# A change to a kernel

A Trainium2 kernel in Tile. Each change is traced through the code before it is run; then its result is given, and at the end why.

## The inputs

From the reference program:

~~~python
kernel_name = 'mk_macaron_d1_jaxref_r4_f4f024'
~~~

The reference program's inputs, by name, type and shape:

~~~text
L0_attn_x: float32 [4, 2048, 256]
L0_attn_ln1_w: float32 [256]
L0_attn_qw: float32 [256, 256]
L0_attn_kw: float32 [256, 256]
L0_attn_vw: float32 [256, 256]
L0_attn_bw: float32 [256, 8]
L0_attn_aw: float32 [256, 8]
L0_attn_A_log: float32 [8]
L0_attn_dt_bias: float32 [8]
L0_attn_gw: float32 [256, 256]
L0_attn_onorm_w: float32 [32]
L0_attn_ow: float32 [256, 256]
L0_attn_ln2_w: float32 [256]
L0_attn_fcw: float32 [256, 1024]
L0_attn_pw: float32 [1024, 256]
L0_ffn_router_w: float32 [8, 256]
L0_ffn_wg: float32 [8, 256, 1024]
L0_ffn_wu: float32 [8, 256, 1024]
L0_ffn_wd: float32 [8, 1024, 256]
~~~

## The kernel

This version passes the check below. Parts that the changes do not touch are left out, as marked.

~~~python
from contextlib import ExitStack
import numpy as np
import concourse.bass as bass
import concourse.tile as tile
from concourse import mybir
from concourse._compat import with_exitstack
F32 = mybir.dt.float32
BF16 = mybir.dt.bfloat16
I32 = mybir.dt.int32
AF = mybir.ActivationFunctionType
ALU = mybir.AluOpType
AX = mybir.AxisListType
PSUM = bass.MemoryType.PSUM
DRAM = bass.MemoryType.DRAM
P = 128
B = 4
C = 32
GC = 4
D = 256
H = 8
HD = 32
E = 8
FF = 1024
LN_EPS = 1e-5
RMS_EPS = 1e-6
RSQRT_MAGIC = float(0x5F3759DF)
_COLS = {}
_W = 0
for _n, _w in (
    ("ident", P), ("blk", P), ("after", P), ("upto", P), ("prior", P), ("mle", C), ("eye", C), ("rev8", E),
    ("before", P), ("iota", P), ("below", C),
):
    _COLS[_n] = (_W, _W + _w)
    _W += _w
_KEPT = _COLS["before"][0]
_PLACE = _W
_PLACES = 64
_FIND = _W + 4 * _PLACES
_STEPS = 60
_FINDS = 2 * P + E + _STEPS
def constants():
    p = np.arange(P)
    b, t = p // C, p % C
    same = b[:, None] == b[None, :]
    c = {
        "ident": np.eye(P),
        "blk": same,
        "before": same & (t[:, None] < t[None, :]),
# ... lines 49 to 66 left out
    steps = [k << b for b in range(28, -1, -2) for k in range(4)]
    find = (
        p[:, None] // k == p[None, :] // k, p[:, None] < p[None, :], p[:, None] == k * np.arange(E),
        np.broadcast_to(np.array(steps, np.int32).view(np.float32), (P, _STEPS)),
    )
    out[:, _FIND:] = np.concatenate(find, axis=1)
    return out
def bc(ap, axes, shape):
    for a in axes:
        ap = ap.unsqueeze(a)
    return ap.to_broadcast(list(shape))
@with_exitstack
def macaron_kernel(
    ctx: ExitStack,
    tc: tile.TileContext,
    x, ln1_w, qw, kw, vw, bw, aw, A_log, dt_bias, gw, onorm_w, ow, ln2_w, fcw, pw,
    router_w, wg, wu, wd, consts, out,
):
    nc = tc.nc
    T = x.shape[1]
    NCH = T // C
    NG = NCH // GC
    N = B * T
    CAP = max(1, int(1.25 * N / E))
    NT = -(-CAP // P)
    HC = NCH // 2
    assert NT * P == CAP and NCH == _PLACES
    xf, outf = (a.rearrange("b t d -> (b t) d") for a in (x, out))
    cpool = ctx.enter_context(tc.tile_pool(name="consts", bufs=1))
    dram = ctx.enter_context(tc.tile_pool(name="scratch", bufs=1, space=DRAM))
    cst = cpool.tile([P, _KEPT], F32, name="cst")
    nc.sync.dma_start(out=cst, in_=consts[:, :_KEPT])
    K = {n: cst[:, lo:hi] for n, (lo, hi) in _COLS.items() if hi <= _KEPT}
    ident = K["ident"]
    before16 = cpool.tile([P, P], BF16, name="before16")
    blk16 = cpool.tile([P, P], BF16, name="blk16")
    iota16 = cpool.tile([P, P], BF16, name="iota16")
    ident16 = cpool.tile([P, P], BF16, name="ident16")
    below16 = cpool.tile([P, C], BF16, name="below16")
    with tc.tile_pool(name="cst_b", bufs=1) as bp:
        brief = bp.tile([P, _W - _KEPT], F32, name="cst_b")
# ... lines 108 to 110 left out
        nc.vector.tensor_copy(blk16, K["blk"])
        nc.vector.tensor_copy(ident16, K["ident"])
    rw = cpool.tile([P, 2, E], F32, name="rw")
    with tc.tile_pool(name="rwp", bufs=1) as rp, tc.tile_pool(name="rwps", bufs=1, space=PSUM) as rps:
        rw_raw = rp.tile([E, D], F32, name="rw_raw")
        nc.sync.dma_start(out=rw_raw, in_=router_w)
        rwt = rps.tile([P, 2, E], F32, name="rwt")
        for k in range(2):
            nc.tensor.transpose(rwt[:, k, :], rw_raw[:, k * P : (k + 1) * P], ident[:E, :E])
        nc.vector.tensor_copy(rw, rwt)
    def rsqrt(pool, y, a, n, tag):
        half = pool.tile([P, n], F32, tag=f"rsq_h{tag}", name="rsq_h")
        w = pool.tile([P, n], F32, tag=f"rsq_w{tag}", name="rsq_w")
        nc.vector.tensor_scalar(y.bitcast(I32), a.bitcast(I32), -0.5, RSQRT_MAGIC, ALU.mult, ALU.add)
        nc.vector.tensor_scalar(half, a, -0.5, None, ALU.mult)
        for _ in range(3):
            nc.vector.tensor_tensor(w, y, y, ALU.mult)
            nc.vector.tensor_tensor(w, w, half, ALU.mult)
            nc.vector.scalar_tensor_tensor(y, w, 1.5, y, ALU.add, ALU.mult)
    def load_group(xt, g, rows):
        for b in range(B):
            r0 = b * T + g * GC * C
            nc.sync.dma_start(
                out=xt[b * C : (b + 1) * C, :, :],
                in_=rows[r0 : r0 + GC * C, :].rearrange("(c t) d -> t c d", t=C),
            )
    def store_group(rows, xt, g):
        for b in range(B):
            r0 = b * T + g * GC * C
            nc.sync.dma_start(
                out=rows[r0 : r0 + GC * C, :].rearrange("(c t) d -> t c d", t=C),
                in_=xt[b * C : (b + 1) * C, :, :],
            )
    def top2(pool, logits, W):
        n = logits.shape[1]
        TE = [P, n, E]
        def t(shape, name):
            return pool.tile(shape, F32, tag=f"t2_{name}", name=name)
# ... lines 149 to 157 left out
        for k in range(2):
# ... lines 159 to 164 left out
            if k == 0:
                nc.vector.scalar_tensor_tensor(pr, ohk, -2.0, pr, ALU.mult, ALU.add)
            oh.append(ohk)
            mk.append(mxk)
        den = t([P, n], "den")
        nc.vector.tensor_tensor(den, mk[0], mk[1], ALU.add)
# ... lines 171 to 176 left out
    def first_norm(brief, W, xn_d):
        MC = 8
        xc, nc_ = (a.rearrange("(p c) d -> p c d", p=P) for a in (xf, xn_d))
        logits = brief.tile([P, NCH, E], F32, name="logits")
        with tc.tile_pool(name="in", bufs=3) as ip, tc.tile_pool(name="in_t", bufs=3, space=PSUM) as tps, tc.tile_pool(
            name="in_l", bufs=2, space=PSUM
        ) as lps:
            some = [MC // 2] * 2
            c0 = 0
            for IC in some + [MC] * ((NCH - 2 * MC) // MC) + some:
                xt = ip.tile([P, MC, D], F32, name="xt_in")[:, :IC, :]
                nc.sync.dma_start(out=xt, in_=xc[:, c0 : c0 + IC, :])
                st = ip.tile([P, MC, 6], F32, name="in_st")
                mv = ip.tile([P, MC, 2], F32, name="in_mv")[:, :IC, :]
# ... lines 191 to 193 left out
                ve = ip.tile([P, MC], F32, name="in_ve")[:, :IC]
                nc.vector.tensor_scalar(ve, mv[:, :, 1], LN_EPS, None, ALU.add)
                r = ip.tile([P, MC], F32, name="in_r")[:, :IC]
                rsqrt(ip, r, ve, IC, "in")
                nm = ip.tile([P, MC], F32, name="in_nm")[:, :IC]
                nc.vector.scalar_tensor_tensor(nm, mv[:, :, 0], -1.0, r, ALU.mult, ALU.mult)
                xn = ip.tile([P, MC, D], F32, name="in_xn")[:, :IC, :]
                for c in range(IC):
                    if c % 2:
                        nc.scalar.activation(
                            xn[:, c, :], xt[:, c, :], AF.Identity, scale=r[:, c : c + 1], bias=nm[:, c : c + 1]
                        )
                    else:
                        nc.vector.tensor_scalar(
                            xn[:, c, :], xt[:, c, :], mv[:, c, 0:1], r[:, c : c + 1], ALU.subtract, ALU.mult
                        )
                nc.sync.dma_start(out=nc_[:, c0 : c0 + IC, :], in_=xn)
                pl = lps.tile([P, MC, E], F32, name="pl_in")[:, :IC, :]
                for c in range(0, IC, 2):
                    tp = tps.tile([P, 2, 2, P], F32, name="tp_in")
                    for i in range(2):
                        for k in range(2):
                            nc.tensor.transpose(tp[:, i, k, :], xn[:, c + i, k * P : (k + 1) * P], ident)
                    xnT = ip.tile([P, 2, 2, P], F32, name="in_xnT")
                    nc.scalar.copy(xnT, tp)
                    for i in range(2):
                        for k in range(2):
                            nc.tensor.matmul(
                                pl[:, c + i, :], xnT[:, i, k, :], rw[:, k, :], start=(k == 0), stop=(k == 1)
                            )
                nc.scalar.copy(logits[:, c0 : c0 + IC, :], pl)
                c0 += IC
                if c0 % (2 * MC) == 0:
# ... lines 227 to 229 left out
    def load_expert(wp, e):
        wg_e = wp.tile([P, 2, FF], F32, name="wg_e")
        wu_e = wp.tile([P, 2, FF], F32, name="wu_e")
        wd_e = wp.tile([P, FF // P, D], F32, name="wd_e")
        behind(nc.sync.dma_start(out=wg_e, in_=wg[e].rearrange("(k p) f -> p k f", p=P)))
        behind(nc.sync.dma_start(out=wu_e, in_=wu[e].rearrange("(k p) f -> p k f", p=P)))
        behind(nc.sync.dma_start(out=wd_e, in_=wd[e].rearrange("(k p) d -> p k d", p=P)))
        return wg_e, wu_e, wd_e
    def route(brief, m, W, wp, ready):
        aM = brief.tile([P, E, NCH], BF16, name=f"aM_{m}")
        bM = brief.tile([P, E, NCH], BF16, name=f"bM_{m}")
        wM = [brief.tile([P, E, NCH], BF16, name=f"wM{k}_{m}") for k in range(3)]
        assert NCH <= 256
        ET = [P, E, NCH]
        by_row = m == 1
        with tc.tile_pool(name=f"route{m}", bufs=1) as rp, tc.tile_pool(
            name=f"route_b{m}", bufs=2
        ) as rb, tc.tile_pool(name=f"route_ps{m}", bufs=1, space=PSUM) as ps, tc.tile_pool(
            name=f"route_pb{m}", bufs=2, space=PSUM
        ) as psb:
            find = rp.tile([P, _FINDS], F32, name="find")
            nc.sync.dma_start(out=find, in_=consts[:, _FIND:])
            expert16 = rp.tile([P, P], BF16, name="expert16")
            nc.vector.tensor_copy(expert16, find[:, :P])
            ahead16 = rp.tile([P, P], BF16, name="ahead16")
            nc.vector.tensor_copy(ahead16, find[:, P : 2 * P])
            first = find[:, 2 * P : 2 * P + E]
            steps = find[:, 2 * P + E :].bitcast(I32)
            ones16 = rp.tile([P, P], BF16, name="ones16")
            nc.vector.memset(ones16, 1.0)
            on = rp.tile([P, 2, E, NCH], F32, name="on")
            nc.gpsimd.memset(on, 1.0)
            nc.gpsimd.memset(on[:, :, :, 0:1], 0.0)
            rest = W
            for k in range(3):
                nc.scalar.copy(wM[k], rest)
                if k < 2:
                    less = rp.tile(ET, F32, name=f"less{k}")
# ... lines 268 to 270 left out
            WL = rp.tile([P, N // 16], F32, name="WL")
            nc.sync.dma_start(out=WL, in_=wl_d.rearrange("e (k p) c -> (e k) (p c)", k=P // E))
            ready.extend(load_expert(wp, e) for e in range(2))
            if by_row:
                for c in range(0, N, N // 8):
                    behind(nc.sync.dma_start(out=x1_d[c : c + N // 8, :], in_=xf[c : c + N // 8, :]))
            tl = rp.tile([P, 1], I32, name="tl")
            nc.vector.memset(tl, 0)
            for n in range(_STEPS // 4):
                cand = rb.tile([P, 4], I32, tag="cand", name="cand")
# ... lines 281 to 283 left out
                cnt = rb.tile([P, 3], F32, tag="cnt", name="cnt")
                for k in range(3):
                    over = rb.tile([P, N // 16], BF16, tag="over", name="over")
# ... lines 287 to 290 left out
                cnt16 = rb.tile([P, 3], BF16, tag="cnt16", name="cnt16")
                nc.vector.tensor_scalar(cnt16, cnt, -256.0, None, ALU.add)
                pc = psb.tile([P, 3], F32, tag="pc", name="pc")
                nc.tensor.matmul(pc, expert16, cnt16, start=True, stop=True)
                nc.vector.scalar_tensor_tensor(
                    cand[:, 1:].bitcast(F32), pc, float(CAP - 256 * P // E), cand[:, 1:].bitcast(F32),
                    ALU.is_ge, ALU.mult,
                )
                tl = rb.tile([P, 1], I32, tag="tl", name="tl")
                nc.vector.tensor_reduce(tl.bitcast(F32), cand.bitcast(F32), AX.X, ALU.max)
            PE3 = [P, 3, E]
            t3 = rp.tile(PE3, BF16, name="t3")
            tf = [rp.tile([P, E], F32, name=f"tf{k}") for k in range(2)]
# ... lines 304 to 308 left out
            p3 = psb.tile(PE3, F32, tag="pc", name="p3")
            nc.tensor.matmul(
                p3.rearrange("p k e -> p (k e)"), ones16, t3.rearrange("p k e -> p (k e)"), start=True, stop=True
            )
            thr = rp.tile([P, E], F32, name="thr")
            nc.vector.tensor_reduce(thr, p3.rearrange("p k e -> p e k"), AX.X, ALU.add)
            above = rp.tile(ET, F32, name="above")
            equal = rp.tile(ET, BF16, name="equal")
            upto = rp.tile([P, 2, E, NCH], F32, name="upto")
            eq_c = rp.tile(ET, F32, name="eq_c")
# ... lines 319 to 321 left out
            if by_row:
                nc.scalar.copy(eq_c, equal)
            else:
                pt = psb.tile(ET, F32, tag="pc", name="pt")
                nc.tensor.matmul(pt.rearrange(flat), blk16, equal.rearrange(flat), start=True, stop=True)
                nc.scalar.copy(eq_c, pt)
            nc.vector.tensor_tensor(above, W, thr_b, ALU.is_gt)
            if not by_row:
                pe = psb.tile(ET, F32, tag="pc", name="pe")
                nc.tensor.matmul(pe.rearrange(flat), before16, equal.rearrange(flat), start=True, stop=True)
            for k, x_ in enumerate((above, eq_c)):
                nc.vector.tensor_tensor_scan(
# ... lines 334 to 336 left out
            last16 = rp.tile([P, E], BF16, name="last16")
            nc.vector.tensor_copy(last16, upto[:, 0, :, NCH - 1])
            last_e = rp.tile([P, E], BF16, name="last_e")
            last = rp.tile([P, E], F32, name="last")
            po = ps.tile(PE3, F32, name="po")
            nc.tensor.matmul(po[:, 0, :], ahead16, last16, start=True, stop=True)
            nc.tensor.matmul(po[:, 1, :], ones16, last16, start=True, stop=True)
            if by_row:
                nc.vector.tensor_copy(last_e, upto[:, 1, :, NCH - 1])
                nc.tensor.matmul(po[:, 2, :], ahead16, last_e, start=True, stop=True)
            else:
                nc.vector.tensor_copy(last, upto[:, 1, :, NCH - 1])
                nc.tensor.matmul(po[:, 2, :], K["prior"], last, start=True, stop=True)
            nc.vector.tensor_tensor(eq_c, upto[:, 1], eq_c, ALU.subtract)
            if not by_row:
                nc.vector.tensor_tensor(eq_c, eq_c, pe, ALU.add)
            off = rp.tile(PE3, F32, name="off")
            nc.vector.tensor_copy(off, po)
            more = rp.tile([P, E], F32, name="more")
            nc.vector.scalar_tensor_tensor(more, off[:, 1], -float(CAP), off[:, 2], ALU.add, ALU.add)
            nc.vector.tensor_tensor(eq_c, eq_c, bc(more, [2], ET), ALU.add)
            kept = rp.tile(ET, F32, name="kept")
            nc.vector.scalar_tensor_tensor(kept, eq_c, 0.0, equal, ALU.is_lt, ALU.mult)
            nc.vector.scalar_tensor_tensor(kept, eq_c, float(CAP + 1), kept, ALU.add, ALU.mult)
            pm = rp.tile(ET, F32, name="pm")
# ... lines 362 to 364 left out
            pmi = rp.tile(ET, I32, name="pmi")
            nc.vector.tensor_scalar(pmi, pm, -1.0, None, ALU.add)
            ai = rp.tile(ET, I32, name="ai")
            nc.vector.tensor_scalar(ai, pmi, P - 1, None, ALU.bitwise_and)
            nc.vector.tensor_copy(aM, ai)
            bi = rp.tile(ET, I32, name="bi")
# ... lines 371 to 373 left out
    def places(rp, m):
        lo = _PLACE + 2 * (m - 1) * NCH
        place = rp.tile([P, 2 * NCH], F32, name="place")
        nc.sync.dma_start(out=place, in_=consts[:, lo : lo + 2 * NCH])
        place16 = rp.tile([P, 2, NCH], BF16, name="place16")
        nc.vector.tensor_copy(place16.rearrange("p a c -> p (a c)"), place)
        return place16
    def experts(m, wp, ready, place16, aM, bM, wM, xn_d, acc):
        with tc.tile_pool(name=f"ex{m}", bufs=2) as ep, tc.tile_pool(name=f"ex_g{m}", bufs=4) as gp, tc.tile_pool(
            name=f"ex_ps{m}", bufs=2, space=PSUM
        ) as ps, tc.tile_pool(name=f"ex_p1{m}", bufs=1, space=PSUM) as ps1:
            for e in range(E):
                wg_e, wu_e, wd_e = ready[e] if e < len(ready) else load_expert(wp, e)
                bb = ep.tile([P, NCH, 5, NT], BF16, name="bb")
                SH = [P, NCH, NT]
                one = ep.tile(SH, BF16, name="one")
                nc.vector.tensor_tensor(
                    one, bc(bM[:, e, :], [2], SH), bc(iota16[:, :NT], [1], SH), ALU.is_equal
                )
                for k, of in enumerate((place16[:, 0], place16[:, 1], *(w[:, e, :] for w in wM))):
                    nc.vector.tensor_tensor(bb[:, :, k, :], one, bc(of, [2], SH), ALU.mult)
                pi = ps1.tile([P, 5, NT], F32, name="pi")
                for hf in range(NCH // HC):
                    oa = ep.tile([P, HC, P], BF16, name="oa")
                    nc.vector.tensor_tensor(
                        oa, bc(aM[:, e, hf * HC : (hf + 1) * HC], [2], [P, HC, P]),
                        bc(iota16, [1], [P, HC, P]), ALU.is_equal,
                    )
                    for c in range(HC):
                        cc = hf * HC + c
                        nc.tensor.matmul(pi, oa[:, c, :], bb[:, cc, :, :], start=(cc == 0), stop=(cc == NCH - 1))
                pis = ep.tile([P, 5, NT], F32, name="pis")
                nc.vector.tensor_copy(pis, pi)
                idx = ep.tile([P, NT], I32, name="idx")
                nc.vector.scalar_tensor_tensor(idx, pis[:, 0, :], float(P), pis[:, 1, :], ALU.mult, ALU.add)
                ws = ep.tile([P, NT], F32, name="ws")
                nc.vector.tensor_tensor(ws, pis[:, 3, :], pis[:, 4, :], ALU.add)
                nc.vector.tensor_tensor(ws, ws, pis[:, 2, :], ALU.add)
                xT = ep.tile([P, 2, CAP], F32, name="xT")
                for t in range(NT):
                    xg = gp.tile([P, D], F32, name="xg")
                    nc.gpsimd.indirect_dma_start(
                        out=xg, out_offset=None, in_=xn_d[:],
                        in_offset=bass.IndirectOffsetOnAxis(ap=idx[:, t : t + 1], axis=0),
                    )
                    tp = ps1.tile([P, 2, P], F32, name="tpx")
                    for k in range(2):
                        nc.tensor.transpose(tp[:, k, :], xg[:, k * P : (k + 1) * P], ident)
                    nc.vector.tensor_copy(xT[:, :, t * P : (t + 1) * P], tp)
                for t0 in range(0, NT, 4):
                    nt = min(4, NT - t0)
                    n = nt * P
                    cols = slice(t0 * P, t0 * P + n)
                    hT = ep.tile([P, FF // P, 4 * P], F32, name="hT")
                    for f in range(FF // P):
                        fs = slice(f * P, (f + 1) * P)
                        pg = ps.tile([P, 4 * P], F32, name="pg")
                        pu = ps.tile([P, 4 * P], F32, name="pu")
                        for k in range(2):
                            nc.tensor.matmul(pg[:, :n], wg_e[:, k, fs], xT[:, k, cols], start=(k == 0), stop=(k == 1))
                        for k in range(2):
                            nc.tensor.matmul(pu[:, :n], wu_e[:, k, fs], xT[:, k, cols], start=(k == 0), stop=(k == 1))
                        sg = ep.tile([P, 4 * P], F32, name="sg")
                        nc.scalar.activation(sg[:, :n], pg[:, :n], AF.Silu)
                        nc.vector.tensor_tensor(hT[:, f, :n], sg[:, :n], pu[:, :n], ALU.mult)
                    for t in range(t0, t0 + nt):
                        po = ps.tile([P, D], F32, name="po")
                        for f in range(FF // P):
                            nc.tensor.matmul(
                                po, hT[:, f, (t - t0) * P : (t - t0 + 1) * P], wd_e[:, f, :],
                                start=(f == 0), stop=(f == FF // P - 1),
                            )
                        eo = gp.tile([P, D], F32, name="eo")
                        nc.scalar.activation(eo, po, AF.Identity, scale=ws[:, t : t + 1])
                        nc.gpsimd.indirect_dma_start(
                            out=acc[:], out_offset=bass.IndirectOffsetOnAxis(ap=idx[:, t : t + 1], axis=0),
                            in_=eo, in_offset=None, compute_op=ALU.add,
                        )
    def attention(x1_d, logits, xn_d, x2_d):
        GH = GC * H
        CH = [P, GC, H]
        CHI = [P, GC, H, C]
        HF = C // 2
        with ExitStack() as st:
            def pool(name, bufs, **kw):
                return st.enter_context(tc.tile_pool(name=f"at_{name}", bufs=bufs, **kw))
            wp, p1, p2, p3, p4 = pool("w", 1), pool("1", 1), pool("2", 2), pool("3", 3), pool("4", 4)
            p5, p6 = pool("5", 5), pool("6", 6)
            pv = pool("v", 12)
            pj = pool("pj", 2, space=PSUM)
            tpp = pool("tp", 2, space=PSUM)
            mp = pool("m", 2, space=PSUM)
            chp = pool("ch", 2, space=PSUM)
            wk = wp.tile([P, 2, 4 * D], F32, name="wk")
# ... lines 468 to 471 left out
            wba = wp.tile([P, 2, 2 * H], F32, name="wba")
            for j, w in enumerate((bw, aw)):
                nc.sync.dma_start(out=wba[:, :, j * H : (j + 1) * H], in_=w.rearrange("(k p) f -> p k f", p=P))
            wo = wp.tile([P, 2, D], F32, name="wo")
            nc.sync.dma_start(out=wo, in_=ow.rearrange("(k p) f -> p k f", p=P))
            wf = wp.tile([P, 2, FF], F32, name="wf")
            nc.sync.dma_start(out=wf, in_=fcw.rearrange("(k p) f -> p k f", p=P))
            wpj = wp.tile([P, FF // P, D], F32, name="wpj")
            nc.sync.dma_start(out=wpj, in_=pw.rearrange("(k p) d -> p k d", p=P))
            n1 = wp.tile([P, 2], F32, name="n1")
            n2 = wp.tile([P, 2], F32, name="n2")
# ... lines 483 to 485 left out
            on = wp.tile([P, 1], F32, name="on")
# ... lines 487 to 493 left out
            nA = wp.tile([P, H], F32, name="nA")
# ... lines 495 to 497 left out
            dtb = wp.tile([P, H], F32, name="dtb")
            nc.sync.dma_start(out=dtb, in_=dt_bias.partition_broadcast(P))
            def by_sequence(out, lhsT, rhs, first):
                for b in range(B):
                    q = slice(b * C, (b + 1) * C)
                    nc.tensor.matmul(
                        out[q], lhsT[q], rhs[q], start=first, stop=True, skip_group_check=True
                    )
            def newton(p, y, a, n, tag):
                w = p.tile([P, n], F32, tag=f"nw_{tag}", name="nw")
                nc.vector.tensor_scalar(y.bitcast(I32), a.bitcast(I32), -0.5, RSQRT_MAGIC, ALU.mult, ALU.add)
                for half, add in ((-3 / 16, 9 / 16), (64 / 9, -10 / 3)):
                    nc.vector.scalar_tensor_tensor(w, y, half, y, ALU.mult, ALU.mult)
                    nc.vector.tensor_tensor(w, w, a, ALU.mult)
                    nc.vector.scalar_tensor_tensor(w if add < 0 else y, w, add, w if add < 0 else y, ALU.add, ALU.mult)
                nc.vector.scalar_tensor_tensor(y, w, 5.0, y, ALU.add, ALU.mult)
            def stats(xt, c, mv):
                sx = p4.tile([P, 6], F32, tag="ln_st", name="ln_st")
                nc.vector.bn_stats(sx, xt[:, c, :])
                nc.vector.bn_aggr(mv[:, c, :], sx)
            def transposed(src, dst):
                tp = tpp.tile([P, 2, P], F32, tag="tp", name="tp")
                for k in range(2):
                    nc.tensor.transpose(tp[:, k, :], src[:, k * P : (k + 1) * P], ident)
                with urgent():
                    nc.scalar.copy(dst, tp)
            def urgent():
                return tc.high_priority(offset=2000)
            def first():
                return tc.high_priority(offset=1000)
            live = {}
            def stage_load(g):
                G = live[g] = {}
                xt = G["xt"] = p5.tile([P, GC, D], F32, tag="xt", name="xt")
                load_group(xt, g, x1_d)
                mv = G["mv"] = p6.tile([P, GC, 2], F32, tag="mv", name="mv")
                yield 0, 6
# ... lines 535 to 537 left out
                vv = p5.tile([P, 2, GC], F32, tag="vv", name="vv")
                r = G["r"] = p6.tile([P, 2, GC], F32, tag="r", name="r")
# ... lines 540 to 542 left out
                nm = G["nm"] = p6.tile([P, GC], F32, tag="nm", name="nm")
                nc.vector.scalar_tensor_tensor(nm, mv[:, :, 0], -1.0, r[:, 0, :], ALU.mult, ALU.mult)
                yield 0, 0.4, False, 1.8
            def stage_proj(g):
                G = live[g]
                xt, mv, r = G["xt"], G["mv"], G["r"]
                kq = G["kq"] = p2.tile([P, GC, 2, H, HD], F32, tag="kq", name="kq")
                ba = G["ba"] = p2.tile([P, GC, 2, H], F32, tag="ba", name="ba")
                vg = G["vg"] = []
                yield 0, 0.2
                for c in range(GC):
                    hh = p3.tile([P, D], F32, tag="hh", name="hh")
# ... lines 555 to 558 left out
                    hT = p3.tile([P, 2, P], F32, tag="hT", name="hT")
                    transposed(hh, hT)
                    yield 0.25, 0.7
                    vg.append(pv.tile([P, 2, H, HD], F32, tag="vg", name="vg"))
                    for j, dst in ((0, kq[:, c]), (1, vg[c])):
                        pp = pj.tile([P, 2 * D], F32, tag="pj", name="pp")
                        for k in range(2):
                            nc.tensor.matmul(
                                pp, hT[:, k, :], wk[:, k, j * 2 * D : (j + 1) * 2 * D],
                                start=(k == 0), stop=(k == 1),
# ... lines 569 to 573 left out
                    pb = tpp.tile([P, 2 * H], F32, tag="tp", name="pb")
                    for k in range(2):
                        nc.tensor.matmul(pb, hT[:, k, :], wba[:, k, :], start=(k == 0), stop=(k == 1))
                    nc.scalar.copy(ba[:, c].rearrange("p a h -> p (a h)"), pb)
                    yield 0.4, 0
            def stage_prep(g):
                G = live[g]
                kq, ba = G["kq"], G["ba"]
                be = p2.tile(CH, F32, tag="be", name="be")
                nc.scalar.activation(be, ba[:, :, 0, :], AF.Exp, scale=-1.0)
                za = p1.tile(CH, F32, tag="za", name="za")
                ea = p1.tile(CH, F32, tag="ea", name="ea")
# ... lines 586 to 588 left out
                nc.scalar.activation(ea, ea, AF.Exp)
                yield 0, 1.2, False, 0.4, True
                with first():
                    nc.vector.tensor_scalar(be, be, 1.0, None, ALU.add)
                    nc.vector.reciprocal(be, be)
                with first():
                    sa = p1.tile(CH, F32, tag="sa", name="sa")
                    nc.vector.tensor_scalar(sa, ea, 2.0, None, ALU.add)
                    nc.vector.reciprocal(sa, sa)
                    nc.vector.tensor_tensor(sa, sa, ea, ALU.mult)
                yield 0, 0.3, False, 1.2, True
                with first():
                    s2 = p1.tile(CH, F32, tag="s2", name="s2")
                    nc.vector.tensor_tensor(s2, sa, sa, ALU.mult)
                    qa = p1.tile(CH, F32, tag="qa", name="qa")
                    nc.vector.tensor_scalar(qa, s2, 1.0 / 15, None, ALU.mult)
                for o in (13, 11, 9, 7, 5, 3):
                    with first():
                        nc.vector.scalar_tensor_tensor(qa, qa, 1.0 / o, s2, ALU.add, ALU.mult)
                    if o == 9:
                        yield 0, 0.2, False, 0.9, True
                with first():
                    nc.vector.scalar_tensor_tensor(qa, qa, 1.0, sa, ALU.add, ALU.mult)
                    nc.vector.tensor_scalar(za, za, 0.0, None, ALU.max)
                    nc.vector.scalar_tensor_tensor(za, qa, 2.0, za, ALU.mult, ALU.add)
                    gg = p1.tile(CH, F32, tag="gg", name="gg")
                    nc.vector.tensor_tensor(gg, za, bc(nA, [1], CH), ALU.mult)
                yield 0, 0.2, False, 1.4, True
                gm = p1.tile(CHI, F32, tag="gm", name="gm")
                for c in range(GC):
                    nc.gpsimd.tensor_tensor(gm[:, c], bc(gg[:, c], [2], [P, H, C]), bc(K["mle"], [1], [P, H, C]), ALU.mult)
                ss = p1.tile([P, GC, 2, H], F32, tag="ss", name="ss")
                for c in range(GC):
                    sq = p3.tile([P, 2, H, C], F32, tag="kqT", name="sq")
# ... lines 623 to 628 left out
                pe = tpp.tile([P, 2, GH], F32, tag="tp", name="pe")
                ggf = gg.rearrange("p c h -> p (c h)")
                nc.tensor.matmul(pe[:, 0, :], K["upto"], ggf, start=True, stop=True)
                nc.tensor.matmul(pe[:, 1, :], K["blk"], ggf, start=True, stop=True)
                eG = p2.tile([P, 2, GC, H], F32, tag="eG", name="eG")
                nc.scalar.activation(eG.rearrange("p a c h -> p a (c h)"), pe, AF.Exp)
                ed = p1.tile([P, GH, C], F32, tag="ed", name="ed")
                for i in range(2):
                    hs = slice(i * GH // 2, (i + 1) * GH // 2)
                    pd = mp.tile([P, GH // 2, C], F32, tag="m", name="pd")
# ... lines 639 to 647 left out
                rk = G["rk"] = p4.tile([P, GC, 2, H], F32, tag="rk", name="rk")
# ... lines 649 to 656 left out
                KP = G["KP"] = p2.tile([P, GC, H, 2, C], F32, tag="KP", name="KP")
                WQD = G["WQD"] = p2.tile([P, GC, H, 3, C], F32, tag="WQD", name="WQD")
                A = p1.tile([P, GC, H, C], F32, tag="A", name="A")
# ... lines 660 to 662 left out
                for c in range(GC + 1):
                    if c < GC:
                        kqT.append(p3.tile([P, 2, H, C], F32, tag="kqT", name="kqT"))
# ... lines 666 to 674 left out
                    pg = mp.tile([P, H, 2, C], F32, tag="m", name="pgk")
# ... lines 676 to 684 left out
                X = p1.tile([P, C * C], F32, tag="gm", name="X")
# ... lines 686 to 703 left out
                for j in range(1, C - 1):
                    n = C - 1 - j
                    tm = p1.tile([P, C * C // 4], F32, tag="tm", name="tm")
# ... lines 707 to 719 left out
                XT = G["XT"] = p2.tile([P, GC, H, C], F32, tag="XT", name="XT")
# ... lines 721 to 725 left out
                for c in range(GC):
                    pW = mp.tile([P, H, C], F32, tag="m", name="pW")
# ... lines 728 to 732 left out
            def stage_chain(g):
                G = live[g]
                vg, XT, WQD, KP = (G[n] for n in ("vg", "XT", "WQD", "KP"))
                HH = H // 2
                xt, r, nm = (G[n] for n in ("xt", "r", "nm"))
                O = p1.tile([P, GC, H, HD], F32, tag="O", name="O")
                os_ = p1.tile([P, GC, H], F32, tag="os", name="os_")
                for c in range(GC):
                    pc = [chp.tile([P, HH, 3, C], F32, tag="ch", name="pc") for _ in range(2)]
# ... lines 742 to 747 left out
                    for f in range(2):
                        for i in range(HH):
                            by_sequence(pc[f][:, i], live["S", f][:, i, :], WQD[:, c, f * HH + i], False)
                        Z.append(p2.tile([P, HH, C], F32, tag=f"Z{f}", name="Z"))
# ... lines 752 to 754 left out
                    for f in range(2):
                        for i in range(HH):
                            by_sequence(pc[f][:, i, 1:], Z[f][:, i, :], KP[:, c, f * HH + i], False)
                        OS = p2.tile([P, HH, 2, C], F32, tag=f"S{f}", name="OS")
# ... lines 759 to 763 left out
                    so = p2.tile([P, H, HD], F32, tag="so", name="so")
# ... lines 765 to 771 left out
                ro = p2.tile(CH, F32, tag="ro", name="ro")
# ... lines 773 to 778 left out
                x1 = G["x1"] = p2.tile([P, GC, D], F32, tag="x1", name="x1")
                sx = G["sx"] = p2.tile([P, GC], F32, tag="sx", name="sx")
                for c in range(GC):
# ... lines 782 to 784 left out
                    oT = p3.tile([P, 2, P], F32, tag="hT", name="oT")
# ... lines 786 to 790 left out
                    pp = tpp.tile([P, D], F32, tag="tp", name="ppo")
                    for k in range(2):
                        nc.tensor.matmul(pp, oT[:, k, :], wo[:, k, :], start=(k == 0), stop=(k == 1))
                    with urgent():
                        nc.vector.scalar_tensor_tensor(x1[:, c, :], pp, 0.5, x1[:, c, :], ALU.mult, ALU.add)
                    junk = p2.tile([P, D], F32, tag="so", name="junk")
                    nc.scalar.activation(junk, x1[:, c, :], AF.Square, accum_out=sx[:, c : c + 1])
                    yield 0.86, 0.2, False, 0.42, True
            def stage_out(g):
                G = live[g]
                xt, x1, sx = (G[n] for n in ("xt", "x1", "sx"))
                nc.vector.tensor_scalar(sx, sx, 1.0 / D, RMS_EPS, ALU.mult, ALU.add)
                rx = p2.tile([P, GC], F32, tag="rx", name="rx")
                newton(p2, rx, sx, GC, "x")
                for c in range(GC):
                    nc.gpsimd.tensor_tensor(xt[:, c, :], xt[:, c, :], x1[:, c, :], ALU.add)
                yield 0, 1.2, False, 1.8
                mv = p2.tile([P, GC, 2], F32, tag="mv2", name="mv2")
                for c0 in range(0, GC, 2):
                    hT2 = p2.tile([P, 2, 2 * P], F32, tag="hT2", name="hT2")
                    for i in range(2):
                        c = c0 + i
                        hh = p3.tile([P, D], F32, tag="hh", name="hh2")
# ... lines 814 to 817 left out
                    mT = p1.tile([P, FF // P, 2 * P], F32, tag="mT", name="mT")
                    for f in range(0, FF // P, 2):
                        pm_ = pj.tile([P, 2, 2 * P], F32, tag="pj", name="pm_")
                        for i in range(2):
                            for k in range(2):
                                nc.tensor.matmul(
                                    pm_[:, i, :], wf[:, k, (f + i) * P : (f + i + 1) * P], hT2[:, k, :],
                                    start=(k == 0), stop=(k == 1),
# ... lines 826 to 830 left out
                    for i in range(2):
                        c = c0 + i
                        py = pj.tile([P, D], F32, tag="pj", name="py")
                        for f in range(FF // P):
                            nc.tensor.matmul(
                                py, mT[:, f, i * P : (i + 1) * P], wpj[:, f, :],
                                start=(f == 0), stop=(f == FF // P - 1),
                            )
                            if f % 2 == 1 and f < FF // P - 1:
                                yield 0.86, 0
                        with urgent():
# ... lines 842 to 845 left out
                ve = p2.tile([P, GC], F32, tag="ve", name="ve")
                nc.vector.tensor_scalar(ve, mv[:, :, 1], LN_EPS, None, ALU.add)
                r3 = p2.tile([P, GC], F32, tag="r3", name="r3")
                newton(p2, r3, ve, GC, "r")
                nm3 = p2.tile([P, GC], F32, tag="nm3", name="nm3")
                nc.vector.scalar_tensor_tensor(nm3, mv[:, :, 0], -1.0, r3, ALU.mult, ALU.mult)
                yield 0, 0.5, False, 1.6
                xn = p1.tile([P, GC, D], F32, tag="xn", name="xn")
                for c in range(GC):
# ... lines 855 to 858 left out
                    xnT = p3.tile([P, 2, P], F32, tag="hT", name="xnT")
                    transposed(xn[:, c, :], xnT)
                    yield 0.25, 0.7
                    pl = tpp.tile([P, E], F32, tag="tp", name="pl")
                    for k in range(2):
                        nc.tensor.matmul(pl, xnT[:, k, :], rw[:, k, :], start=(k == 0), stop=(k == 1))
                    nc.scalar.copy(logits[:, g * GC + c, :], pl)
                    yield 0.4, 0.3
                store_group(xn_d, xn, g)
                del live[g]
            plans = {}
            def weave(stages, period):
                now = since = 0.0
                small = False
                last = len(stages) - 1
                taken = set()
                def vector(t, work, urgent):
                    n, k = round(10 * work), round(10 * t)
                    while n > 0:
# ... lines 878 to 889 left out
                while done[last] < NG - 1:
                    for i, (begin, n, stage, held) in enumerate(stages):
                        g = done[i] + 1
                        if todo[i] or g == NG or (i and done[i - 1] < g):
                            continue
                        if all(done[j] >= g - b for j, b in held):
                            known = plans.get(stage)
                            todo[i] = [now, 0.0, n, stage(g), known, plans.setdefault(stage, []), 0]
                    ready = [i for i, t in enumerate(todo) if t and t[0] <= now]
                    if not ready:
                        now = min(t[0] for t in todo if t)
                        continue
                    turn = small if now - since < (1.6 if small else 2.4) else not small
                    def rank(i):
                        t = todo[i]
                        coming = t[4][t[6]] if t[4] and t[6] < len(t[4]) else (0, 0, False)
                        due = (done[i] + 1 + stages[i][0]) * period + t[1]
                        return bool(coming[0]) and 1 + (coming[2] != turn), due
                    i = min(ready, key=rank)
                    t = todo[i]
                    step = next(t[3], None)
                    if step is None:
                        todo[i] = None
                        done[i] += 1
                        continue
                    pe, wait, is_small, work, urgent = (*step, *(False, 0, False)[len(step) - 2 :])
                    step = (pe, wait + work, is_small)
                    if t[4] is None:
                        t[5].append(step)
                    t[6] += 1
                    if step[0] and is_small != small:
                        small, since = not small, now
                        now += 0.2
                    now += step[0]
                    begin = now if step[0] else t[0]
                    end = vector(begin, work, urgent)
                    t[0] = (begin if urgent is None else end) + wait
                    total = sum(x[0] + x[1] for x in t[4]) if t[4] else t[2]
                    t[1] += (step[0] + step[1]) / total * t[2]
            for f in range(2):
                live["S", f] = p2.tile([P, H // 2, 2, C], F32, tag=f"S{f}", name="S0")[:, :, 1]
# ... lines 931 to 937 left out
            )
            with tc.manual_schedule(engines={mybir.EngineType.PE}):
                weave(stages, 78)
    keep = ctx.enter_context(tc.tile_pool(name="keep", bufs=1))
    xn1 = dram.tile([N, D], F32, name="xn1")
    xn2 = dram.tile([N, D], F32, name="xn2")
    x1_d = dram.tile([N, D], F32, name="x1_d")
    wl_d = dram.tile([E, P, NCH], F32, name="wl_d")
    with tc.tile_pool(name="brief1", bufs=1) as brief:
        W = brief.tile([P, E, NCH], F32, name="W1")
        first_norm(brief, W, xn1)
        with tc.tile_pool(name="ex_w1", bufs=2) as wp, tc.tile_pool(name="place1", bufs=1) as rp:
            ready, place16 = [], places(rp, 1)
            found = route(brief, 1, W, wp, ready)
            experts(1, wp, ready, place16, *found, xn1, x1_d)
    logits2 = keep.tile([P, NCH, E], F32, name="logits2")
    attention(x1_d, logits2, xn2, outf)
    with tc.tile_pool(name="brief2", bufs=1) as brief:
        W = brief.tile([P, E, NCH], F32, name="W2")
        with tc.tile_pool(name="top2", bufs=1) as pool:
            top2(pool, logits2, W)
        with tc.tile_pool(name="ex_w2", bufs=2) as wp, tc.tile_pool(name="place2", bufs=1) as rp:
            ready, place16 = [], places(rp, 2)
            found = route(brief, 2, W, wp, ready)
            experts(2, wp, ready, place16, *found, xn2, outf)
_INS = [
    "L0_attn_x", "L0_attn_ln1_w", "L0_attn_qw", "L0_attn_kw", "L0_attn_vw", "L0_attn_bw", "L0_attn_aw",
    "L0_attn_A_log", "L0_attn_dt_bias", "L0_attn_gw", "L0_attn_onorm_w", "L0_attn_ow", "L0_attn_ln2_w",
    "L0_attn_fcw", "L0_attn_pw", "L0_ffn_router_w", "L0_ffn_wg", "L0_ffn_wu", "L0_ffn_wd",
]
def kernel(**inputs):
# ... lines 969 to 973 left out
    for name, a in given:
        a = np.ascontiguousarray(a)
        arrays[f"in_{name}_dram"] = a
        args.append(
            nc.dram_tensor(f"in_{name}_dram", a.shape, mybir.dt.from_np(a.dtype), kind="ExternalInput").ap()
        )
    shape = tuple(inputs["L0_attn_x"].shape)
    out = nc.dram_tensor("out_0_dram", shape, F32, kind="ExternalOutput").ap()
# ... lines 982 to 986 left out
~~~

## The check

Each version is built for the chip and then run in the instruction-level simulator with its race detector on. The run must end, and the outputs must be finite and agree with the reference within bounds. A version can fail by a data race, a semaphore race, a deadlock, NaN or inf, wrong values, a read of memory that it has not written, or a refusal by the build. The simulator fills memory that was never written with NaN and refuses most reads of bytes that still belong to an earlier tile. Tile gives a tile its slot at its first write; tiles of one tag take their slots in the order in which the code first writes them, while other ready work may be reordered; a deadlock over slots is found when the kernel is built.

## Change 1, to the kernel above

~~~diff
--- before.py
+++ after.py
@@ -89,7 +89,7 @@
     N = B * T
     CAP = max(1, int(1.25 * N / E))
     NT = -(-CAP // P)
-    HC = NCH // 2
+    HC = NCH // 4
     assert NT * P == CAP and NCH == _PLACES
     xf, outf = (a.rearrange("b t d -> (b t) d") for a in (x, out))
     cpool = ctx.enter_context(tc.tile_pool(name="consts", bufs=1))
@@ -382,8 +382,8 @@
         with tc.tile_pool(name=f"ex{m}", bufs=2) as ep, tc.tile_pool(name=f"ex_g{m}", bufs=4) as gp, tc.tile_pool(
             name=f"ex_ps{m}", bufs=2, space=PSUM
         ) as ps, tc.tile_pool(name=f"ex_p1{m}", bufs=1, space=PSUM) as ps1:
-            for e in range(E):
-                wg_e, wu_e, wd_e = ready[e] if e < len(ready) else load_expert(wp, e)
+            slots = {}
+            def one_hot(e):
                 bb = ep.tile([P, NCH, 5, NT], BF16, name="bb")
                 SH = [P, NCH, NT]
                 one = ep.tile(SH, BF16, name="one")
@@ -392,16 +392,22 @@
                 )
                 for k, of in enumerate((place16[:, 0], place16[:, 1], *(w[:, e, :] for w in wM))):
                     nc.vector.tensor_tensor(bb[:, :, k, :], one, bc(of, [2], SH), ALU.mult)
-                pi = ps1.tile([P, 5, NT], F32, name="pi")
+                parts = []
                 for hf in range(NCH // HC):
-                    oa = ep.tile([P, HC, P], BF16, name="oa")
+                    oa = ep.tile([P, HC, P], BF16, name="oa", bufs=4)
                     nc.vector.tensor_tensor(
                         oa, bc(aM[:, e, hf * HC : (hf + 1) * HC], [2], [P, HC, P]),
                         bc(iota16, [1], [P, HC, P]), ALU.is_equal,
                     )
-                    for c in range(HC):
-                        cc = hf * HC + c
-                        nc.tensor.matmul(pi, oa[:, c, :], bb[:, cc, :, :], start=(cc == 0), stop=(cc == NCH - 1))
+                    parts.append(oa)
+                slots[e] = bb, parts
+            def find(e):
+                bb, parts = slots[e]
+                pi = ps1.tile([P, 5, NT], F32, name="pi")
+                for c in range(NCH):
+                    nc.tensor.matmul(
+                        pi, parts[c // HC][:, c % HC, :], bb[:, c, :, :], start=(c == 0), stop=(c == NCH - 1)
+                    )
                 pis = ep.tile([P, 5, NT], F32, name="pis")
                 nc.vector.tensor_copy(pis, pi)
                 idx = ep.tile([P, NT], I32, name="idx")
@@ -410,16 +416,29 @@
                 nc.vector.tensor_tensor(ws, pis[:, 3, :], pis[:, 4, :], ALU.add)
                 nc.vector.tensor_tensor(ws, ws, pis[:, 2, :], ALU.add)
                 xT = ep.tile([P, 2, CAP], F32, name="xT")
-                for t in range(NT):
-                    xg = gp.tile([P, D], F32, name="xg")
-                    nc.gpsimd.indirect_dma_start(
-                        out=xg, out_offset=None, in_=xn_d[:],
-                        in_offset=bass.IndirectOffsetOnAxis(ap=idx[:, t : t + 1], axis=0),
-                    )
-                    tp = ps1.tile([P, 2, P], F32, name="tpx")
-                    for k in range(2):
-                        nc.tensor.transpose(tp[:, k, :], xg[:, k * P : (k + 1) * P], ident)
-                    nc.vector.tensor_copy(xT[:, :, t * P : (t + 1) * P], tp)
+                slots[e] = idx, ws, xT
+            def gather(e, t):
+                idx, ws, xT = slots[e]
+                xg = gp.tile([P, D], F32, name="xg")
+                nc.gpsimd.indirect_dma_start(
+                    out=xg, out_offset=None, in_=xn_d[:],
+                    in_offset=bass.IndirectOffsetOnAxis(ap=idx[:, t : t + 1], axis=0),
+                )
+                tp = ps1.tile([P, 2, P], F32, name="tpx")
+                for k in range(2):
+                    nc.tensor.transpose(tp[:, k, :], xg[:, k * P : (k + 1) * P], ident)
+                nc.scalar.copy(xT[:, :, t * P : (t + 1) * P], tp)
+            one_hot(0)
+            find(0)
+            for t in range(4):
+                gather(0, t)
+            for e in range(E):
+                wg_e, wu_e, wd_e = ready[e] if e < len(ready) else load_expert(wp, e)
+                idx, ws, xT = slots[e]
+                more = {(0, 2 * i): (0, 4 + i) for i in range(NT - 4)} if e == 0 else {}
+                if e + 1 < E:
+                    more |= {(1, 4 + 2 * i): (e + 1, i) for i in range(6)}
+                    more |= {(2, 4 * i): (e + 1, 6 + i) for i in range(NT - 6)}
                 for t0 in range(0, NT, 4):
                     nt = min(4, NT - t0)
                     n = nt * P
@@ -436,6 +455,10 @@
                         sg = ep.tile([P, 4 * P], F32, name="sg")
                         nc.scalar.activation(sg[:, :n], pg[:, :n], AF.Silu)
                         nc.vector.tensor_tensor(hT[:, f, :n], sg[:, :n], pu[:, :n], ALU.mult)
+                        if (t0 // 4, f) in more:
+                            gather(*more[t0 // 4, f])
+                    if t0 == 0 and e + 1 < E:
+                        one_hot(e + 1)
                     for t in range(t0, t0 + nt):
                         po = ps.tile([P, D], F32, name="po")
                         for f in range(FF // P):
@@ -449,6 +472,8 @@
                             out=acc[:], out_offset=bass.IndirectOffsetOnAxis(ap=idx[:, t : t + 1], axis=0),
                             in_=eo, in_offset=None, compute_op=ALU.add,
                         )
+                    if t0 == 0 and e + 1 < E:
+                        find(e + 1)
     def attention(x1_d, logits, xn_d, x2_d):
         GH = GC * H
         CH = [P, GC, H]
@@ -949,7 +974,8 @@
         with tc.tile_pool(name="ex_w1", bufs=2) as wp, tc.tile_pool(name="place1", bufs=1) as rp:
             ready, place16 = [], places(rp, 1)
             found = route(brief, 1, W, wp, ready)
-            experts(1, wp, ready, place16, *found, xn1, x1_d)
+            if True:
+                experts(1, wp, ready, place16, *found, xn1, x1_d)
     logits2 = keep.tile([P, NCH, E], F32, name="logits2")
     attention(x1_d, logits2, xn2, outf)
     with tc.tile_pool(name="brief2", bufs=1) as brief:
@@ -959,7 +985,8 @@
         with tc.tile_pool(name="ex_w2", bufs=2) as wp, tc.tile_pool(name="place2", bufs=1) as rp:
             ready, place16 = [], places(rp, 2)
             found = route(brief, 2, W, wp, ready)
-            experts(2, wp, ready, place16, *found, xn2, outf)
+            if True:
+                experts(2, wp, ready, place16, *found, xn2, outf)
 _INS = [
     "L0_attn_x", "L0_attn_ln1_w", "L0_attn_qw", "L0_attn_kw", "L0_attn_vw", "L0_attn_bw", "L0_attn_aw",
     "L0_attn_A_log", "L0_attn_dt_bias", "L0_attn_gw", "L0_attn_onorm_w", "L0_attn_ow", "L0_attn_ln2_w",
~~~

### Trace

1. The hunks in order.
   - `HC = NCH // 4` changes the chunk width of the one-hot tile `oa`.
   - The loop head of `experts` becomes `slots = {}` and `one_hot(e)`, which writes `bb`, `one` and four `oa` tiles (tag `oa`, `bufs=4`).
   - `find(e)` accumulates into `pi`, writes `pis`, `idx`, `ws`, and allocates `xT`.
   - `gather(e, t)` writes `xg`, `tpx` and one 128-column block of `xT`; the copy out of PSUM moves from Vector to Scalar.
   - A prologue runs expert 0, and a dictionary `more` places the remaining gathers by `(t0 // 4, f)`.
   - The f loop looks up `more`. After it `one_hot(e + 1)` runs, and after the output loop `find(e + 1)` runs, both at `t0 == 0`.
   - Two calls gain `if True:`, with no effect.

2. The sizes. `assert NT * P == CAP and NCH == _PLACES` fixes NCH = 64, so T = 64 * 32 = 2048 and N = 4 * 2048 = 8192. CAP = int(1.25 * 8192 / 8) = 1280 and NT = 10; 10 * 128 = 1280 satisfies the assert. HC was 32 and is now 16. FF // P = 1024 // 128 = 8.

3. Space for `oa`. Before: 32 * 128 * 2 = 8192 bytes, two slots, 16384 bytes. After: 16 * 128 * 2 = 4096 bytes, four slots, 16384 bytes. The total is the same. No other tile shape changes. PSUM: `ps` holds `pg`, `pu`, `po` twice (6 banks), `ps1` holds `pi` and `tpx` once (2 banks), 8 in all as before.

4. Could the four `oa` slots deadlock? `one_hot(0)` fills four, and `find(0)` reads `parts[c // HC]` for c = 0..63, indices 0..3, with `c % HC` from 0 to 15. `one_hot(1)` is traced after `find(0)`, so its four tiles wait only for matmuls that are already traced and depend on nothing later. `find(1)` follows at the end of the `t0 == 0` trip, before `one_hot(2)` in expert 1. The tag closes. `bb` has two slots and at most two live tiles.

5. Is `pi` accumulated properly? `start=(c == 0)`, `stop=(c == NCH - 1)` over 64 matmuls in one bank, all consecutive in one helper, with `tpx` in another bank. The columns and chunks match those of the old `cc = hf * HC + c`. The result is the same sum.

6. Does `slots[e]` hold the right tuple at each read? `one_hot(e)` stores `bb, parts`, `find(e)` reads that and overwrites it with `idx, ws, xT`, and `gather(e, t)` unpacks three. At the head of expert e + 1, `find(e + 1)` has run at `t0 == 0` of expert e. The names close. `idx`, `ws` and `xT` have two slots each; expert e and e + 1 are alive together, and the tile of e - 1 has its last reader traced before. That holds as well.

7. Is the Scalar copy legal? `nc.scalar.copy(xT[...], tp)` reads fp32 PSUM and writes fp32 SBUF. The Trainium skill's PSUM page gives ScalarE a read port there, so the operand is allowed.

8. Which gathers are issued for expert 0? The prologue calls `gather(0, t)` for t = 0, 1, 2, 3. Then `{(0, 2 * i): (0, 4 + i) for i in range(NT - 4)}` has i = 0..5, so the keys are (0,0), (0,2), (0,4), (0,6), (0,8), (0,10) with blocks 4, 5, 6, 7, 8, 9. The lookup is `if (t0 // 4, f) in more` inside `for f in range(FF // P)`, with f from 0 to 7. Keys (0,0), (0,2), (0,4), (0,6) are met; (0,8) and (0,10) are never met. Blocks 8 and 9 of expert 0 are therefore not gathered.

9. Could another line issue blocks 8 and 9? `gather` is called from the prologue and from the lookup only. No line after the f loop empties the rest of `more`, and the dictionary is rebuilt for e = 1. For t0 = 0, 4, 8 the first key part is 0, 1, 2, and no key (1, f) or (2, f) of expert 0's dictionary maps to (0, 8) or (0, 9). They stay missing.

10. Experts 1 to 7 as well. `{(1, 4 + 2 * i): (e + 1, i) for i in range(6)}` has f = 4, 6, 8, 10, 12, 14; only 4 and 6 are met, blocks 0 and 1. `{(2, 4 * i): (e + 1, 6 + i) for i in range(NT - 6)}` has f = 0, 4, 8, 12; only 0 and 4 are met, blocks 6 and 7. Blocks 2, 3, 4, 5, 8, 9 of each later expert are not written.

11. Who reads them? In expert 0 at t0 = 8, `nt = min(4, 10 - 8)` = 2, n = 256 and `cols = slice(1024, 1280)`. The matmul `nc.tensor.matmul(pg[:, :n], wg_e[:, k, fs], xT[:, k, cols], ...)` reads columns 1024 to 1279 in both k halves. The only writer of `xT` is the copy in `gather`, at `t * P : (t + 1) * P`, which covers columns 0 to 1023 here. No memset of `xT` exists. The read takes bytes that this tile never wrote.

12. What lies there? This is expert 0 of the first call, in the first slot of `xT`, so no earlier expert's `xT` data occupies it as this tile. The pool `ex1` is opened after the `route1` pools and the pools of `first_norm` have closed, so its bytes either were never written or belong to an earlier tile. Exact addresses cannot be formed from the printed lines. In the first case the memory holds NaN, in the second the read is refused. Both are reads of memory that the tile has not written.

13. Remaining places. `eo` and `xg` keep four slots each, and the accumulating scatter goes to `acc` while the gathers read `xn_d`, a different DRAM tensor. The weights keep the same `wp` order. Expert 7 adds nothing to `more`, and its `e + 1 < E` guards hold. Nothing there fails earlier.

14. Weighing. The missing gathers are certain on every schedule, since f never reaches 8. The first read of an unwritten block is expert 0's third trip of the first MoE. Slots, banks and accumulation close, so a build failure or deadlock is less likely. The forecast is a read of unwritten or foreign bytes, with NaN as the alternative way of reporting the same fault.

Verdict before the run: it reads memory that it has not written, or goes out of bounds (chance of passing: 3 in 100).

### Result

The version read memory that it had not written, or went out of bounds.

~~~text
RuntimeError: Attempt to read data for sbuf tensor xT_1534 (id: 340) accessed memory that's uninitialized
~~~

## Trying a fix

Steps 8 to 11 found it: the message's uninitialized `xT_1534` is an `xT` whose blocks hang on `more` keys with f of 8 or more, while FF // P = 8. The name does not give the expert. Every key in all three comprehensions must keep f within 0..7.

~~~diff
--- before.py
+++ after.py
@@ -436,8 +436,8 @@
                 wg_e, wu_e, wd_e = ready[e] if e < len(ready) else load_expert(wp, e)
                 idx, ws, xT = slots[e]
-                more = {(0, 2 * i): (0, 4 + i) for i in range(NT - 4)} if e == 0 else {}
+                more = {(0, i): (0, 4 + i) for i in range(NT - 4)} if e == 0 else {}
                 if e + 1 < E:
-                    more |= {(1, 4 + 2 * i): (e + 1, i) for i in range(6)}
-                    more |= {(2, 4 * i): (e + 1, 6 + i) for i in range(NT - 6)}
+                    more |= {(1, 2 + i): (e + 1, i) for i in range(6)}
+                    more |= {(2, 2 * i): (e + 1, 6 + i) for i in range(NT - 6)}
                 for t0 in range(0, NT, 4):
                     nt = min(4, NT - t0)
~~~

Expert 0 gets blocks 4 to 9 at f = 0..5 of the first trip, before columns 512 onward are read. Later experts get blocks 0 to 5 at f = 2..7 and 6 to 9 at f = 0, 2, 4, 6, after `find(e + 1)`. Keys stay distinct and no tile is added. More gathers now share one `tpx` bank and four `xg` slots, each consumed at once, so a hidden slot deadlock or race is the remaining, small risk. Chance of passing: 91 in 100.

The patched version passed the check.

The run confirms that, with all three key ranges inside f = 0..7, the unwritten read is gone and the outputs agree with the reference; it does not test the three lines separately, and the patched version was not run on a chip. The patch cures the fault and keeps the interleaving. It gives up the wider spacing of the gathers over f. The printed lines show no other place to mend.

## Why change 1 failed

The rule is that every block of `xT` must be written before a matmul reads it; the code and the message settle it. Before the change, `for t in range(NT)` wrote all ten blocks of an expert ahead of the first matmul that reads `xT`, with no key that could be missed.

A chip would be harmed too: by the code, the matmuls would use whatever bytes lay there, and `eo` would be scattered onto real rows through `idx`. That was not run.

The trace in hindsight. Steps 8 and 9 decided it, and steps 10 and 11 hold when recounted. Step 12 left open whether the bytes were never written or an earlier tile's; the message calls the memory "uninitialized". The NaN alternative of steps 12 and 14 did not occur, because the read itself was refused. The patched version's pass bears out steps 4 to 6, which found slots, accumulation and names in order.

To carry over. Where a change scatters work over loop positions through a dictionary of keys, expand every key against the loop's real range and confirm that each entry is met before the first read of what it writes.
